# A change to a kernel

A Trainium2 kernel in raw Bass. Each change is traced through the code before it is run; then its result is given, and at the end why.

## The inputs

The reference program's inputs, by name, type and shape:

~~~text
L0_attn_x: float32 [4, 2048, 256]
L0_attn_in_proj_w: float32 [256, 768]
L0_attn_in_proj_b: float32 [768]
L0_attn_out_proj_w: float32 [256, 256]
L0_attn_out_proj_b: float32 [256]
L0_attn_freqs: float32 [2, 3]
L0_attn_mlp_w1: float32 [2, 7, 64]
L0_attn_mlp_b1: float32 [2, 64]
L0_attn_mlp_w2: float32 [2, 64, 64]
L0_attn_mlp_b2: float32 [2, 64]
L0_attn_mlp_w3: float32 [2, 64, 256]
L0_attn_mlp_b3: float32 [2, 256]
L0_attn_decay: float32 [2, 256]
L0_attn_conv_w: float32 [2, 3, 1, 256]
L0_attn_conv_b: float32 [2, 256]
L0_attn_gate_w: float32 [2, 256, 256]
L0_attn_gate_b: float32 [2, 256]
L0_ffn_fast_b: float32 [16, 16]
L0_ffn_w_fc: float32 [1024, 256]
L0_ffn_w_proj: float32 [256, 1024]
L0_ffn_u: float32 [1024, 16]
L0_ffn_v: float32 [16, 256]
L0_ffn_gate: float32 []
~~~

## The kernel

This version passes the check below. Parts that the changes do not touch are left out, as marked.

~~~python
from contextlib import ExitStack
import concourse.bass as bass
from concourse import mybir
F32 = mybir.dt.float32
F32R = mybir.dt.float32r
I32 = mybir.dt.int32
ALU = mybir.AluOpType
ACT = mybir.ActivationFunctionType
AX = mybir.AxisListType
P = 128
B, L, D = 4, 2048, 256
KT = D // P
HID, RANK = 1024, 16
HT = HID // P
ORDERS, FO, EMB = 2, 64, 3
CH = 512
TT = CH // P
CPB = L // CH
NCH = B * CPB
NA = L // P
BW = 64
SIDES = P // BW
SLOTS_V = D // SIDES
TB = CH // BW
NB = L // BW
PADDED = BW - 1 + L
NEAR = 5
# ... lines 28 to 31 left out
GC = 8
PAIR = GC // SIDES // SIDES
GROUPS = ORDERS * D // GC
GPI = D // GC // (NCH // ORDERS)
ITERS = NCH // ORDERS
# ... lines 37 to 39 left out
SLOTS = 4
TIME_ROW = 64
def setup_stage(nc, hbm, ident, bv_row, flag, V, GC1, Wv, Win, Wgate, eps, half, load_first, norm, weff):
    (in_w, in_b, out_b, freqs, w1, b1, w2, b2, w3, b3, decay, gate_w, fast_b, w_fc, w_proj, u, v, gate,
     filters, fc_hi, fc_lo, proj_t, scales) = hbm
    with ExitStack() as ctx:
        def sb(name, shape, dt=F32):
            return ctx.enter_context(nc.sbuf_tensor(name, shape, dt))
        def sem(name):
            return ctx.enter_context(nc.semaphore(name))
        Vf = V[:, :, :, :].rearrange("p n a c -> p (n a c)")
        Gf = GC1[:, :, :, :].rearrange("p n a c -> p (n a c)")
# ... lines 52 to 113 left out
        ctx.enter_context(nc.allow_non_contiguous_dma(reason="a few small vectors, one value a partition"))
        block = ctx.enter_context(nc.Block())
        @block.sync
        def _(sp):
# ... lines 118 to 137 left out
            for o in range(ORDERS):
                rows = slice(o * FO, (o + 1) * FO)
# ... lines 140 to 151 left out
            rows = filters.rearrange("(w p) j -> p w j", p=P)
# ... lines 153 to 177 left out
        def _(pool):
            pool.iota(jint, [[1, L]], base=0, channel_multiplier=0).then_inc(iota_ready, 1)
            pool.iota(prow[:, :], [[0, 1]], base=0, channel_multiplier=1).then_inc(iota_ready, 1)
            pool.memset(ident[:, :], 0.0).then_inc(ident_zero, 1)
            pool.wait_ge(ident_zero, 1)
            pool.affine_select(out=ident[:, :], in_=ident[:, :], compare_op=ALU.not_equal, fill=1.0, base=0,
                               pattern=[[-1, P]], channel_multiplier=1).then_inc(ident_ready, 1)
            pool.memset(eps[:, :], 1e-5).then_inc(eps_ready, 1)
            pool.memset(half[:, :], -0.5).then_inc(eps_ready, 1)
            pool.wait_ge(eps_ready, 2)
            rstd(pool, 0, True)
            normalise(pool, 0, 0)
        @block.vector
        def _(dve):
# ... lines 192 to 220 left out
            def ternary(nat, tern, sc, th, m, width):
# ... lines 222 to 228 left out
                for i in range(m):
                    last = dve.scalar_tensor_tensor(out=tern[:, i, :], in0=nat[:, i, :], scalar=th[:, i:i + 1],
# ... lines 231 to 234 left out
            for i in range(HT):
                last = dve.scalar_tensor_tensor(out=fc_tern[:, i, :], in0=fc_tern[:, i, :], scalar=fsc[:, i:i + 1],
                                                in1=ps[:, 4 + i // 2, (i % 2) * D:(i % 2 + 1) * D], op0=ALU.mult, op1=ALU.add)
            last.then_inc(tern_ready, 1)
            def filter_tile(w):
# ... lines 240 to 245 left out
                for i, (first, end) in enumerate(((MID_FROM, FAR_FROM), (FAR_FROM, L))):
                    part = hT[:, w, L - end:L - first] if w < KT else hT[:, w, first:end]
# ... lines 248 to 277 left out
        def _(act):
# ... lines 279 to 305 left out
        def _(pe):
# ... lines 307 to 357 left out
def wait_alone(eng, sem, value, passed):
    eng.wait_ge(sem, value)
    eng.sem_inc(passed, 1)
def split_mm(pe, out, w, x, start, stop, **more):
    pe.matmul(out, w[0], x[0], start=start, stop=False, **more)
    pe.matmul(out, w[1], x[0], start=False, stop=False, **more)
    return pe.matmul(out, w[0], x[1], start=False, stop=stop, **more)
def norm_steps(xt, norms, eps, half, x_loaded, stat_done, aggr_done, rstd_step, xn_ready, dve_passed, pool_passed):
    stats, mv, ve, rs, nt = norms[:, :, 0:6], norms[:, :, 6:8], norms[:, :, 8], norms[:, :, 9], norms[:, :, 10]
    def statistics(dve, c, c0, first=False):
# ... lines 368 to 375 left out
    def rstd(pool, c, first=False):
# ... lines 377 to 400 left out
def project_stage(nc, x, xnT_hbm, gc2_hbm, ident, bv_row, V, GC1, Wv, Win, Wgate, eps, xt, x_loaded, xn_ready, norm, taps, bias_in, gc2_saved, xn, xcs, load_ahead):
    with ExitStack() as ctx:
        def sb(name, shape, dt=F32):
            return ctx.enter_context(nc.sbuf_tensor(name, shape, dt))
        def sem(name):
            return ctx.enter_context(nc.semaphore(name))
# ... lines 407 to 413 left out
        pT = ctx.enter_context(nc.psum_tensor("pT", [P, KT, CH], F32))
        pn = ctx.enter_context(nc.psum_tensor("pn", [P, TB, SLOTS_V], F32))
        pc = ctx.enter_context(nc.psum_tensor("pc", [P, 4, CH], F32))
        sp_passed = sem("sp_passed")
# ... lines 418 to 432 left out
        ctx.enter_context(nc.allow_non_contiguous_dma(reason="a few small vectors, one value a partition"))
        block = ctx.enter_context(nc.Block())
# ... lines 435 to 446 left out
        def blocks(row):
            return row.rearrange("p (b j) -> p b j", j=BW)
        def mixed(c):
            return xc_blocks[:, :, c, :] if c < KT else blocks(xc[:, c, :])
# ... lines 451 to 456 left out
        def _(sp):
            sp.sem_inc(gc2_saved, 16)
            def load_x(c, c0):
                sp.dma_start(xt[c0 % 2][:, :, :], x_tile(x, c)).then_inc(x_loaded[c0 % 2], 16)
            def step(s, s0):
                front, ahead, back = has(s0)
                if s0 + 3 < NCH:
                    wait_alone(sp, xT_mm, s + 2, sp_passed)
                    load_x(s + 3, s0 + 3)
                if ahead:
                    for part, done in ((0, xn_hi_done), (1, xn_split)):
                        wait_alone(sp, done, s + 2, sp_passed)
                        sp.dma_start(xnT_hbm[part, bass.ds(s + 1, 1)].rearrange("c p k t -> (c p) k t"),
                                     xn[part][:, :, :].bitcast(F32)).then_inc(xn_saved[part], 16)
                if s0 == NCH:
                    sp.wait_ge(xT_mm, NCH)
                    sp.wait_ge(v_mm, NCH)
                    sp.wait_ge(ctrl_mm, 4 * NCH)
                    for part in range(2):
                        sp.wait_ge(xn_saved[part], 16 * NCH)
                    load_ahead[0](sp)
                if back:
                    wait_alone(sp, gc_done, 4 * s + 4, sp_passed)
                    sp.dma_start(gc2_hbm[bass.ds(s - 1, 1)].rearrange("c p k t -> (c p) k t"), xc[:, KT:2 * KT, :]).then_inc(gc2_saved, 16)
            steps(sp, step)
        @block.gpsimd
        def _(pool):
            def step(s, s0):
                if s0 + 2 < NCH:
                    rstd(pool, s + 2)
                    normalise(pool, s + 2, s0 + 2)
            steps(pool, step)
            pool.wait_ge(gate_mm, 4 * NCH + KT)
            pool.wait_ge(xn_saved[0], 16 * NCH)
            pool.wait_ge(xn_saved[1], 16 * NCH)
            load_ahead[1](pool)
        @block.vector
        def _(dve):
# ... lines 495 to 497 left out
            def step(s, s0):
                front, ahead, back = has(s0)
                par, k = s0 % 2, s0 % 4
                def halo(c):
                    near, far, inner_far, inner_near = (0, CH + 1, CH, 1) if c >= KT else (CH + 1, 0, 1, CH)
# ... lines 503 to 518 left out
                def low(c):
                    if back:
                        dve.wait_ge(xc_hi_done, 4 * s - 4 + c + 1)
                        dve.tensor_tensor(blocks(xcs[c // KT][1][:, c % KT, :]), mixed(c), blocks(xcs[c // KT][0][:, c % KT, :].bitcast(F32)),
                                          ALU.subtract).then_inc(xc_split, 1)
                def gated(c):
                    dve.wait_ge(gate_done, 4 * s - 4 + c + 1)
                    dve.tensor_tensor(mixed(c), blocks(pc[:, c, :]), mixed(c), ALU.mult).then_inc(gc_done, 1)
# ... lines 527 to 563 left out
        def _(act):
            act.activation(table[:, :], eps[:, 0:1], ACT.Sigmoid)
            act.wait_ge(bias_in, 16 * 11)
            def step(s, s0):
# ... lines 568 to 578 left out
                def high(c):
                    if back:
                        act.wait_ge(xc_ready, 4 * s + c + 1)
                        act.activation(blocks(xcs[c // KT][0][:, c % KT, :]), mixed(c), ACT.Copy).then_inc(xc_hi_done, 1)
# ... lines 583 to 617 left out
                if back:
# ... lines 619 to 622 left out
                    act.activation(GC1[:, bass.ds(batch(act, s - 1, s0 - 1), 1), TB * pk:TB * pk + TB, :].rearrange("p n a c -> p (n a) c"),
                                   pn[:, :, :], ACT.Copy).then_inc(gc1_stored, 1)
            steps(act, step)
        @block.tensor
        def _(pe):
            pe.sem_inc(gate_mm, 4)
            pe.sem_inc(gcT_mm, 1)
            Wv_sides = Wv[:, :, :].rearrange("p k (h s c) -> p k h s c", h=KT, s=SIDES)
            def step(s, s0):
                front, ahead, back = has(s0)
                if front:
                    pe.wait_ge(xn_split, s + 1)
                    for c in range(4):
                        if s0 >= 1:
                            pe.wait_ge(gc_done, 4 * s - 4 + c + 1)
                        for k in range(KT):
                            ws = slice(c * P, (c + 1) * P)
# ... lines 640 to 652 left out
                def gates(o):
                    pe.wait_ge(xc_split, 4 * s - 4 + KT * o + KT)
                    for co in range(KT):
                        c = KT * o + co
                        if front:
                            pe.wait_ge(ctrl_copied, 4 * s + c + 1)
                        else:
                            pe.wait_ge(gc_done, 4 * s - 4 + c + 1)
                        for k in range(KT):
                            ws = slice(co * P, (co + 1) * P)
                            last = split_mm(pe, pc[:, c, :], (Wgate[0][:, KT * o + k, ws], Wgate[1][:, KT * o + k, ws]),
                                            (xcs[o][0][:, k, :], xcs[o][1][:, k, :]), k == 0, k == KT - 1)
                        last.then_inc(gate_mm, 1)
# ... lines 666 to 676 left out
                if back:
                    gates(1)
# ... lines 679 to 681 left out
                    else:
                        pe.wait_ge(gc1_stored, s)
                    for i in range(TB):
                        last = pe.transpose(pn[:, TB - 1 - i, :], xc_blocks[:, i, :, :].rearrange("p k j -> p (k j)"), ident[:, :])
                    last.then_inc(gcT_mm, 1)
            steps(pe, step)
def lags(order, A0, count):
# ... lines 689 to 695 stand in the diff
        def sem(name):
            return ctx.enter_context(nc.semaphore(name))
        wproj = sb("wproj", [P, HT, D], F32R)
        Tmid = [sb(f"Tmid{i}", [P, SIDES * PAIR, MID * BW]) for i in range(2)]
        vwin = [sb(f"vwin{i}", [P, SIDES, PAIR, B, NB]) for i in range(2)]
        srow = sb("srow", [P, D])
        xb = sb("xb", [P, TT, D])
        bo_row = sb("bo_row", [P, D])
        r = [sb(f"r{i}", [P, CH]) for i in range(2)]
# ... lines 705 to 711 stand in the diff
        group_mm, window_done = sem("group_mm"), sem("window_done")
        far_loaded, far_used = sem("far_loaded"), sem("far_used")
        y_out = sem("y_out")
        mid_loaded = [sem(f"mid_loaded{i}") for i in range(2)]
        xb_loaded, xb_biased = sem("xb_loaded"), sem("xb_biased")
        scaled = sem("scaled")
        xf_ready = sem("xf_ready")
        fc_mm = sem("fc_mm")
        relu_done = sem("relu_done")
# ... lines 721 to 735 stand in the diff
            for i in range(2):
                sp.sem_inc(mid_loaded[i], 16 * SIDES)
            tail = sp.value_load(flag[0:1, 0:1], min_val=0, max_val=1)
            def loads(order, far):
                def body(m, it, first):
                    for g in range(GPI):
                        G = it * GPI + g
                        def load(buf, A0, count, s):
                            load_T(sp, buf, order, channels(m, g), A0, count, s)
                        if not first or g:
                            wait_alone(sp, group_mm, G + 1, sp_passed)
                            load(T[g % 2], 0, NEAR, T_loaded[g % 2])
                        middle = sp.value_load(flag[0:1, bass.ds(G + 1, 1)], min_val=0, max_val=1)
                        with sp.If(middle > 0):
                            load(Tmid[g % 2], NEAR, MID, mid_loaded[g % 2])
                        with sp.Else():
                            wait_alone(sp, mid_loaded[g % 2], it * (GPI * 8 * SIDES) + (g // 2 + 1) * (16 * SIDES), sp_passed)
                            sp.sem_inc(mid_loaded[g % 2], 16 * SIDES)
                        if far:
                            wait_alone(sp, group_mm, G + 2, sp_passed)
                            for j in range(FARS):
# ... lines 757 to 771 stand in the diff
            def load_xn(c, i):
                load_tokens(pool, c, i)
            def load_xb(it, first=False):
                if not first:
                    wait_alone(pool, xf_saved, it * 16, pool_passed)
                pool.dma_start(xb[:, :, :], x_tiles[bass.ds(it, 1)].rearrange("c p i d -> (c p) i d")).then_inc(xb_loaded, 16)
                wait_alone(pool, xb_loaded, it * 16 + 16, pool_passed)
                pool.tensor_tensor(xb[:, :, :], xb[:, :, :], bo_row[:, :].unsqueeze(1).broadcast_to([P, TT, D]), ALU.add).then_inc(xb_biased, 1)
            def save_xf(it):
                wait_alone(pool, xf_ready, it + 2, pool_passed)
                pool.dma_start(xf_hbm[bass.ds(it, 1)].rearrange("c p i d -> (c p) i d"), xb[:, :, :]).then_inc(xf_saved, 16)
            pool.dma_start(bo_row[:, :], bass.AP(out_b.tensor, 0, [[0, P], [1, D]])).then_inc(bo_in, 16)
            pool.dma_start(srow[:, :], bass.AP(scales.tensor, 0, [[0, P], [1, D]])).then_inc(srow_in, 16)
            pool.wait_ge(xn_loaded, 32)
# ... lines 786 to 788 left out
            with pool.Fori(0, NCH // 2 - 1) as pair:
                for i in range(2):
                    c = pair * 2 + (1 + i)
                    wait_alone(pool, fc_mm, c * HT + HT, pool_passed)
                    wait_alone(pool, xn_loaded, c * 32 + 32, pool_passed)
                    load_xn(c + 1, i)
                    save_xf(c - 1)
                    load_xb(c)
# ... lines 797 to 807 stand in the diff
                dve.tensor_tensor(pp[:, :, :], pp[:, :, :], srow[:, :].unsqueeze(1).broadcast_to([P, TT, D]), ALU.mult).then_inc(scaled, 1)
            def add(it):
                dve.wait_ge(scaled, it + 1)
                dve.wait_ge(xb_biased, it + 1)
                dve.tensor_tensor(xb[:, :, :], pp[:, :, :], xb[:, :, :], ALU.add).then_inc(xf_ready, 1)
            def square(it, m):
                j = m % 2
                dve.wait_ge(relu_done, it * HT + (m + 3))
                dve.tensor_tensor(r[j][:, :], r[j][:, :], r[j][:, :], ALU.mult).then_inc(sq_done, 1)
            def low(it, m):
# ... lines 818 to 824 stand in the diff
                    out = Vs[:, :, bass.ds(channels(m, g), PAIR), :]
                    y = py[g % 2][:, :, 0:PAIR, :, :].rearrange("p r l n a -> p r l (n a)")
                    dve.wait_ge(group_mm, G + 3)
                    if order == 0:
                        dve.tensor_tensor(out, y, Gs[:, :, bass.ds(channels(m, g), PAIR), :], ALU.mult).then_inc(y_out, 1)
                    else:
                        dve.tensor_copy(out, y).then_inc(y_out, 1)
                    square(it, 2 * g)
                    if closing:
                        scale(it - 1)
                    low(it, 2 * g)
# ... lines 836 to 846 stand in the diff
            act.sem_inc(relu_done, 2)
            def window(order, m, it, g):
                G = it * GPI + g
                act.wait_ge(group_mm, G + 1)
                if order:
                    act.wait_ge(y_out, G - GROUPS // ORDERS + 3)
                act.activation(vwin[g % 2][:, :, :, :, :].rearrange("p b l n a -> p b l (n a)"),
                               Vs[:, :, bass.ds(channels(m, g), PAIR), :], ACT.Copy).then_inc(window_done, 1)
            def activate(it, m):
# ... lines 856 to 862 stand in the diff
            def body(order, m, it, last):
                for g in range(GPI):
                    if g < GPI - 1:
                        window(order, m, it, g + 1)
                    elif not last:
                        window(order, m + 1, it + 1, 0)
# ... lines 869 to 880 stand in the diff
            pe.sem_inc(proj_mm, 2)
            pe.sem_inc(xf_ready, 1)
            tail = pe.value_load(flag[0:1, 0:1], min_val=0, max_val=1)
            def fc(it, m, even, passed=None):
                if m == 0:
                    pe.wait_ge(w_in[0], 16)
                    pe.wait_ge(w_in[1], 16)
                    pe.wait_ge(xn_loaded, it * 32 + 32)
                pe.wait_ge(relu_done, it * HT + (m + 1))
# ... lines 890 to 896 stand in the diff
            def proj(it, m, passed=None):
                pe.wait_ge(r_split, it * HT + (m + 3))
                if m == 0:
                    pe.wait_ge(w_in[2], 16)
                    pe.wait_ge(xf_ready, it + 1)
                for i in range(TT):
                    for n, part in enumerate((r_hi, r_lo)):
                        last = pe.matmul(pp[:, i, :], part[m % 2][:, i * P:(i + 1) * P], wproj[:, m, :],
                                         start=(m == 0 and n == 0 and i % 2 == 0), stop=(m == HT - 1 and n == 1),
                                         skip_group_check=True)
                        if i == n == 0 and passed is not None:
                            last.then_inc(passed, 1)
                last.then_inc(proj_mm, 1)
            def mixed(order, far):
                def body(m, it, first):
                    for g in range(GPI):
                        G = it * GPI + g
                        def conv(tile, l, A0, count):
                            for A in range(A0, A0 + count):
                                j = A - A0 if order else A0 + count - 1 - A
                                for side in range(SIDES):
                                    rows = slice(side * BW, (side + 1) * BW)
# ... lines 919 to 924 left out
                        pe.wait_ge(y_out, G + 1)
                        pe.wait_ge(window_done, G + 1)
                        wait_alone(pe, T_loaded[g % 2], it * (GPI * 8 * SIDES) + (g // 2 + 1) * (16 * SIDES), pe_passed)
# ... lines 928 to 930 left out
                        if late:
                            proj(*late[0])
                        fc(it, 2 * g, m % 2)
                        middle = pe.value_load(flag[0:1, bass.ds(G + 1, 1)], min_val=0, max_val=1)
                        with pe.If(middle > 0):
                            wait_alone(pe, mid_loaded[g % 2], it * (GPI * 8 * SIDES) + (g // 2 + 2) * (16 * SIDES), pe_passed)
                            for l in range(PAIR):
                                conv(Tmid[g % 2], l, NEAR, MID)
                        for j in range(FARS if far else 0):
                            wait_alone(pe, far_loaded, G * (16 * SIDES * FARS) + 16 * SIDES * (j + 1), pe_passed)
                            for l in range(PAIR):
                                last = conv(T[1 - g % 2], l, NEAR + MID + NEAR * j, NEAR)
                            last.then_inc(far_used, 1)
                        if late:
# ... lines 945 to 1059 stand in the diff
                for t in range(TB):
                    last = pe.transpose(pT[i][:, t, :, :].rearrange("p k j -> p (k j)"), V[:, c // CPB, (c % CPB) * TB + t, :], ident[:, :])
                last.then_inc(yT_mm, 1)
            def projected(c, j):
                i = j % 2
                pe.wait_ge(yg_split, c + 1)
                pe.wait_ge(out_ready, c + 1)
                for t in range(TT):
                    ts = slice(t * P, (t + 1) * P)
                    for k in range(KT):
# ... lines 1070 to 1083 stand in the diff
    fc_hi = nc.dram_tensor("fc_hi", [P, KT, HID], F32).ap()
    fc_lo = nc.dram_tensor("fc_lo", [P, KT, HID], F32).ap()
    proj_t = nc.dram_tensor("proj_t", [P, HT, D], F32).ap()
    xnT_hbm = nc.dram_tensor("xnT_hbm", [2, NCH, P, KT, CH], F32).ap()
    gc2_hbm = nc.dram_tensor("gc2_hbm", [NCH, P, KT, CH], F32).ap()
    scales = nc.dram_tensor("scales", [1, D], F32).ap()
    xf_hbm = nc.dram_tensor("xf_hbm", [NCH, P, TT, D], F32).ap()
    with ExitStack() as ctx:
        def sb(name, shape, dt=F32):
            return ctx.enter_context(nc.sbuf_tensor(name, shape, dt))
        ident = sb("ident", [P, P])
        bv_row = sb("bv_row", [P, SLOTS_V])
        flag = sb("flag", [1, 1 + GROUPS], I32)
        eps, half = sb("eps", [P, TT]), sb("half", [P, TT])
        V = sb("V", [P, B, NB, SLOTS_V])
        GC1 = sb("GC1", [P, B, NB, SLOTS_V])
        lead = sb("lead", [P, 2 * SIDES * PAIR * NEAR * BW])
        split_a = sb("split_a", [P, 2, KT * CH], F32R)
        split_b = sb("split_b", [P, 2, KT * CH], F32R)
        xm = sb("tokens", [P, 2, 2, KT, CH], F32R)
        T = [lead[:, i * SIDES * PAIR * NEAR * BW:(i + 1) * SIDES * PAIR * NEAR * BW].rearrange("p (c j) -> p c j", c=SIDES * PAIR) for i in range(2)]
        wfc = [half_.rearrange("p (k h) -> p k h", k=KT) for half_ in (split_a[:, :, :].rearrange("p s (k c) -> p (s k c)", k=KT), split_b[:, :, :].rearrange("p s (k c) -> p (s k c)", k=KT))]
        T_loaded = [ctx.enter_context(nc.semaphore(f"T_loaded{i}")) for i in range(2)]
        w_in = [ctx.enter_context(nc.semaphore(n)) for n in ("fc_hi_in", "fc_lo_in", "down_in")]
        xn_loaded = ctx.enter_context(nc.semaphore("xn_loaded"))
        gc2_saved = ctx.enter_context(nc.semaphore("gc2_saved"))
        with ExitStack() as weights:
# ... lines 1111 to 1115 left out
            Wgate = [weights.enter_context(nc.sbuf_tensor(f"wgate_{part}", [P, ORDERS * KT, D], F32R)) for part in ("hi", "lo")]
# ... lines 1117 to 1120 left out
            x_loaded = [weights.enter_context(nc.semaphore(f"x_loaded{i}")) for i in range(2)]
            stat_done, aggr_done, rstd_step, xn_ready = (weights.enter_context(nc.semaphore(n)) for n in ("stat_done", "aggr_done", "rstd_step", "xn_ready"))
            dve_passed, pool_passed = (weights.enter_context(nc.semaphore(n)) for n in ("dve_norm_passed", "pool_norm_passed"))
            norm = norm_steps(xt, norms, eps, half, x_loaded, stat_done, aggr_done, rstd_step, xn_ready, dve_passed, pool_passed)
            bias_in = weights.enter_context(nc.semaphore("bias_in"))
            hankel = bass.AP(filters.tensor, 0, [[1, BW], [PADDED, ORDERS * D], [1, L]])
            def load_T(sp, buf, order, channel, A0, count, s):
                at = lags(order, A0, count)
                for side in range(SIDES):
                    row = channel * SIDES + (order * D + side * SLOTS_V)
                    sp.dma_start(buf[side * BW:(side + 1) * BW], hankel[:, bass.ds(row, SIDES * PAIR), at:at + count * BW]).then_inc(s, 16)
            def load_tokens(eng, c, i):
                for part in range(2):
                    eng.dma_start(xm[:, i, part, :, :].bitcast(F32), xnT_hbm[part, bass.ds(c, 1)].rearrange("c p k t -> (c p) k t")).then_inc(xn_loaded, 16)
            def load_leading(sp):
                load_T(sp, T[0], 0, 0, 0, NEAR, T_loaded[0])
                for i, src in enumerate((fc_hi, fc_lo)):
                    sp.dma_start(wfc[i].bitcast(F32), src).then_inc(w_in[i], 16)
            def load_first_tokens(pool):
                load_tokens(pool, 0, 0)
            def load_first(sp):
# ... lines 1142 to 1144 left out
                for o in range(ORDERS):
# ... lines 1146 to 1148 left out
                    sp.dma_start(taps[:, cs, 4], conv_b[o, :].rearrange("(c p) -> p c", p=P)).then_inc(bias_in, 16)
                    sp.dma_start(taps[:, cs, 5], gate_b[o, :].rearrange("(c p) -> p c", p=P)).then_inc(bias_in, 16)
            setup_stage(nc, hbm, ident, bv_row, flag, V, GC1, Wv, Win, Wgate, eps, half, load_first, norm,
                        [xm[:, i, :, :, :].rearrange("p s k t -> p (s k t)").rearrange("p (k h) -> p k h", k=KT) for i in range(2)])
            project_stage(nc, x, xnT_hbm, gc2_hbm, ident, bv_row, V, GC1, Wv, Win, Wgate, eps, xt, x_loaded, xn_ready, norm, taps, bias_in, gc2_saved, xn, xcs,
                          (load_leading, load_first_tokens))
        Gf = GC1[:, :, :, :].rearrange("p n a c -> p (n a c)")
        slot = KT * CH
# ... lines 1157 to 1162 stand in the diff
        def load_gates(sp, c, j):
            saved = gc2_hbm[bass.ds(c, 1)].rearrange("c (s p) k t -> (c k) p s t", s=SIDES)
            for k in range(KT):
                sp.dma_start(gc2[j][k * BW:(k + 1) * BW], saved[k]).then_inc(gc2_loaded[j], 16)
        def load_sum(sp, c, j):
            sp.dma_start(xf[j], xf_hbm[bass.ds(c, 1)].rearrange("c p i d -> (c p) i d")).then_inc(xf_loaded[j], 16)
        def load_output(sp):
            sp.wait_ge(gc2_saved, 16 * NCH + 16)
            for k in range(KT):
                sp.dma_start(wo[k * BW:(k + 1) * BW], out_w.rearrange("(k s p) c -> k p s c", k=KT, s=SIDES)[k]).then_inc(wo_in, 16)
            for j in range(SLOTS):
# ... lines 1174 to 1181 stand in the diff
        "ffn_u", "ffn_v", "ffn_gate"]
def kernel(**inputs):
    import numpy as _np
    import concourse.bacc as _bacc
    from concourse import mybir as _mybir
    from concourse.bass_utils import run_bass_kernel_spmd as _run
    nc = _bacc.Bacc("TRN2", target_bir_lowering=False, num_devices=1)
    arrays, args = {}, []
    for name in _INS:
        a = _np.ascontiguousarray(inputs["L0_" + name])
        arrays[f"in_{name}"] = a
        args.append(nc.dram_tensor(f"in_{name}", a.shape, _mybir.dt.from_np(a.dtype), kind="ExternalInput").ap())
# ... lines 1194 to 1197 left out
~~~

## The check

Each version is built for the chip and then run in the instruction-level simulator with its race detector on. The run must end, and the outputs must be finite and agree with the reference within bounds. A version can fail by a data race, a semaphore race, a deadlock, NaN or inf, wrong values, a read of memory that it has not written, or a refusal by the build. The simulator fills memory that was never written with NaN and refuses most reads of bytes that still belong to an earlier tile.

## Change 1, to the kernel above

~~~diff
--- before.py
+++ after.py
@@ -689,7 +689,8 @@
     return BW * (NB - A0 - count) if order == 0 else BW * A0
 def channels(m, g):
     return m * (GPI * PAIR) + g * PAIR
-def mix_stage(nc, load_output, xf_saved, gc2_saved, x, filters, fc_hi, fc_lo, proj_t, xnT_hbm, xf_hbm, out_b, scales, flag, V, GC1, T, wfc, xm, T_loaded, w_in, xn_loaded, load_T, load_tokens):
+def mix_stage(nc, load_output, xf_saved, gc2_saved, x, filters, fc_hi, fc_lo, proj_t, xnT_hbm, xf_hbm, out_b, scales, flag, V, GC1, T, wfc, xm, split, T_loaded, w_in, xn_loaded, load_T, load_tokens,
+              out, load_gates, load_sum, ident, gc2, xf, wo, yg, gc2_loaded, xf_loaded, wo_in):
     with ExitStack() as ctx:
         def sb(name, shape, dt=F32):
             return ctx.enter_context(nc.sbuf_tensor(name, shape, dt))
@@ -705,7 +706,7 @@
         r_hi = [sb(f"r_hi{i}", [P, CH], F32R) for i in range(2)]
         r_lo = [sb(f"r_lo{i}", [P, CH], F32R) for i in range(2)]
         py = [ctx.enter_context(nc.psum_tensor(f"py{i}", [P, SIDES, 2 * PAIR, B, NB], F32)) for i in range(2)]
-        pf = [ctx.enter_context(nc.psum_tensor(f"pf{i}", [P, CH], F32)) for i in range(2)]
+        pf = ctx.enter_context(nc.psum_tensor("pf", [P, 2, CH], F32))
         pp = ctx.enter_context(nc.psum_tensor("pp", [P, TT, D], F32))
         bo_in, srow_in = sem("bo_in"), sem("srow_in")
         sp_passed, pool_passed, pe_passed = sem("sp_passed"), sem("pool_passed"), sem("pe_passed")
@@ -721,15 +722,28 @@
         sq_done, r_hi_done = sem("sq_done"), sem("r_hi_done")
         r_split = sem("r_split")
         proj_mm = sem("proj_mm")
+        pT = [p[:, :, :, :, :].rearrange("p r l n a -> p (r l n a)").rearrange("p (t k j) -> p t k j", t=TB, k=KT) for p in py]
+        po = [pf[:, :, :].rearrange("p j (t d) -> p (j t) d", d=D), pp[:, :, :]]
+        wos = [xm[:, 0, 0, :, :].rearrange("p k t -> p (k t)")[:, part * KT * D:(part + 1) * KT * D].rearrange("p (k d) -> p k d", k=KT) for part in range(2)]
+        ygs = [[split[:, part, :].rearrange("p (k t) -> p k t", k=KT) for part in range(2)], [xm[:, 1, part, :, :] for part in range(2)]]
+        out_tiles = out.rearrange("n (q i p) d -> (n q) p i d", i=TT, p=P)
+        wo_hi_ready, wo_split = sem("wo_hi_ready"), sem("wo_split")
+        yT_mm, yg_ready = sem("yT_mm"), sem("yg_ready")
+        yg_hi_done, yg_split = sem("yg_hi_done"), sem("yg_split")
+        out_mm, out_ready = sem("out_mm"), sem("out_ready")
+        out_saved = [sem(f"out_saved{i}") for i in range(SLOTS)]
         ctx.enter_context(nc.allow_non_contiguous_dma(reason="a few small vectors, one value a partition"))
         block = ctx.enter_context(nc.Block())
         Vs = V[:, :, :, :].rearrange("p n a (b c) -> p b c (n a)", b=SIDES)
         Gs = GC1[:, :, :, :].rearrange("p n a (b c) -> p b c (n a)", b=SIDES)
-        def lagging(eng, order, body):
+        def lagging(eng, order, body, closing=False):
             if order == 0:
                 body(0, 0, True)
-            with eng.Fori(1 - order, ITERS) as m:
+            end = ITERS - (closing and order == ORDERS - 1)
+            with eng.Fori(1 - order, end) as m:
                 body(m, m + ITERS * order, False)
+            if end < ITERS:
+                body(end, end + ITERS * order, False)
         @block.sync
         def _(sp):
             sp.sem_inc(group_mm, 2)
@@ -757,15 +771,33 @@
                                 load(T[1 - g % 2], NEAR + MID + NEAR * j, NEAR, far_loaded)
                                 wait_alone(sp, far_used, G * FARS + (j + 1), sp_passed)
                 lagging(sp, order, body)
-            with sp.If(tail > 0):
+            def gates(c, j):
+                wait_alone(sp, yg_ready, c - SLOTS + 3, sp_passed)
+                load_gates(sp, c, j)
+            def sums(c, j):
+                wait_alone(sp, out_saved[j], (c - j) * (16 // SLOTS), sp_passed)
+                load_sum(sp, c, j)
+            def stages(far):
                 for order in range(ORDERS):
-                    loads(order, True)
+                    loads(order, far)
+                sp.wait_ge(y_out, GROUPS // ORDERS + 2)
+                sp.wait_ge(xf_saved, 16 * SLOTS)
+                load_output(sp)
+                sp.wait_ge(xf_saved, 16 * NCH)
+                for c in (SLOTS, SLOTS + 1):
+                    gates(c, c % SLOTS)
+                with sp.Fori(1, NCH // SLOTS - 1) as m:
+                    for j in range(SLOTS):
+                        gates(m * SLOTS + (j + 2), (j + 2) % SLOTS)
+                        sums(m * SLOTS + j, j)
+                for c in range(NCH - SLOTS, NCH):
+                    if c + 2 < NCH:
+                        gates(c + 2, (c + 2) % SLOTS)
+                    sums(c, c % SLOTS)
+            with sp.If(tail < 1):
+                stages(False)
             with sp.Else():
-                for order in range(ORDERS):
-                    loads(order, False)
-            sp.wait_ge(y_out, GROUPS // ORDERS + 2)
-            sp.wait_ge(xf_saved, 16 * SLOTS)
-            load_output(sp)
+                stages(True)
         @block.gpsimd
         def _(pool):
             x_tiles = x.rearrange("n (q i p) d -> (n q) p i d", i=TT, p=P)
@@ -797,11 +829,21 @@
             save_xf(NCH - 2)
             load_xb(NCH - 1)
             save_xf(NCH - 1)
+            with pool.Fori(0, NCH // SLOTS) as m:
+                for j in range(SLOTS):
+                    c = m * SLOTS + j
+                    wait_alone(pool, out_ready, c + 3, pool_passed)
+                    pool.dma_start(out_tiles[bass.ds(c, 1)].rearrange("c p i d -> (c p) i d"), xf[j]).then_inc(out_saved[j], 16)
+            for j in range(SLOTS):
+                pool.wait_ge(out_saved[j], 16 * NCH // SLOTS)
         @block.vector
         def _(dve):
             dve.wait_ge(gc2_saved, 16 * NCH + 16)
             dve.sem_inc(y_out, 2)
             dve.sem_inc(r_split, 2)
+            dve.sem_inc(yg_ready, 2)
+            dve.sem_inc(out_ready, 2)
+            dve.sem_inc(out_mm, 2)
             dve.wait_ge(srow_in, 16)
             def scale(it):
                 dve.wait_ge(proj_mm, it * HT + HT + 2)
@@ -818,7 +860,26 @@
                 j = m % 2
                 dve.wait_ge(r_hi_done, it * HT + (m + 1))
                 dve.tensor_tensor(r_lo[j][:, :], r[j][:, :], r_hi[j][:, :].bitcast(F32), ALU.subtract).then_inc(r_split, 1)
+            def blocks(rows):
+                return rows.rearrange("p k (t j) -> p k t j", j=BW)
+            def gated(c, j):
+                dve.wait_ge(yT_mm, c + 1)
+                dve.wait_ge(gc2_loaded[j], (c - j) * (16 * KT // SLOTS) + 16 * KT)
+                dve.tensor_tensor(blocks(yg[j % 2]), pT[j % 2].rearrange("p t k j -> p k t j"), blocks(gc2[j]), ALU.mult).then_inc(yg_ready, 1)
+            def yg_low(c, j):
+                i = j % 2
+                dve.wait_ge(yg_hi_done, c + 1)
+                dve.tensor_tensor(ygs[i][1], yg[i], ygs[i][0].bitcast(F32), ALU.subtract).then_inc(yg_split, 1)
+            def summed(c, j):
+                dve.wait_ge(out_mm, c + 3)
+                dve.wait_ge(xf_loaded[j], (c - j) * (16 // SLOTS) + 16)
+                dve.tensor_tensor(xf[j], po[j % 2], xf[j], ALU.add).then_inc(out_ready, 1)
+            def output(c, j):
+                gated(c, j)
+                summed(c - 2, (j + 2) % SLOTS)
+                yg_low(c, j)
             def body(order, m, it, first):
+                last = isinstance(it, int) and it == NCH - 1
                 for g in range(GPI):
                     G = it * GPI + g
                     closing = g == 0 and not first
@@ -836,11 +897,26 @@
                     if closing:
                         add(it - 1)
                     square(it, 2 * g + 1)
+                    if last and g == 1:
+                        dve.wait_ge(wo_hi_ready, 1)
+                        dve.tensor_tensor(wos[1], wo, wos[0].bitcast(F32), ALU.subtract).then_inc(wo_split, 1)
+                    if last and g == GPI - 1:
+                        gated(0, 0)
                     low(it, 2 * g + 1)
             for order in range(ORDERS):
-                lagging(dve, order, lambda m, it, first: body(order, m, it, first))
+                lagging(dve, order, lambda m, it, first: body(order, m, it, first), True)
+            yg_low(0, 0)
+            gated(1, 1)
             scale(NCH - 1)
             add(NCH - 1)
+            yg_low(1, 1)
+            for c in (2, 3):
+                output(c, c)
+            with dve.Fori(1, NCH // SLOTS) as m:
+                for j in range(SLOTS):
+                    output(m * SLOTS + j, j)
+            for c in (NCH - 2, NCH - 1):
+                summed(c, c % SLOTS)
         @block.scalar
         def _(act):
             act.dma_start(wproj[:, :, :].bitcast(F32), proj_t).then_inc(w_in[2], 16)
@@ -856,7 +932,7 @@
                 uu, j = it * HT + m, m % 2
                 act.wait_ge(fc_mm, uu + HT + 1)
                 act.wait_ge(r_split, uu + 1)
-                act.activation(r[j][:, :], pf[j][:, :], ACT.Relu).then_inc(relu_done, 1)
+                act.activation(r[j][:, :], pf[:, j, :], ACT.Relu).then_inc(relu_done, 1)
                 act.wait_ge(sq_done, uu + 1)
                 act.wait_ge(proj_mm, uu + 1)
                 act.activation(r_hi[j][:, :], r[j][:, :], ACT.Copy).then_inc(r_hi_done, 1)
@@ -869,12 +945,24 @@
                     elif order < ORDERS - 1:
                         window(order + 1, 0, it + 1, 0)
                     activate(it, 2 * g)
+                    if last and order == ORDERS - 1 and g == 0:
+                        act.wait_ge(wo_in, 16 * KT)
+                        act.wait_ge(fc_mm, (NCH - 1) * HT + HT)
+                        act.activation(wos[0], wo, ACT.Copy).then_inc(wo_hi_ready, 1)
                     activate(it, 2 * g + 1)
             window(0, 0, 0, 0)
             for order in range(ORDERS):
                 with act.Fori(0, ITERS - 1) as m:
                     body(order, m, m + ITERS * order, False)
                 body(order, ITERS - 1, ITERS * order + ITERS - 1, True)
+            def high(c, i):
+                act.wait_ge(yg_ready, c + 3)
+                act.wait_ge(out_mm, c + 1)
+                act.activation(ygs[i][0], yg[i], ACT.Copy).then_inc(yg_hi_done, 1)
+            act.wait_ge(fc_mm, NCH * HT + HT)
+            with act.Fori(0, NCH // 2) as m:
+                for i in range(2):
+                    high(m * 2 + i, i)
         @block.tensor
         def _(pe):
             pe.sem_inc(fc_mm, HT)
@@ -890,7 +978,7 @@
                 ws = slice(m * P, (m + 1) * P)
                 for k in range(KT):
                     tokens = [xm[:, bass.ds(even, 1), part, k, :].rearrange("p s t -> p (s t)") for part in range(2)]
-                    last = split_mm(pe, pf[m % 2][:, :], (wfc[0][:, k, ws], wfc[1][:, k, ws]), tokens, k == 0, k == KT - 1)
+                    last = split_mm(pe, pf[:, m % 2, :], (wfc[0][:, k, ws], wfc[1][:, k, ws]), tokens, k == 0, k == KT - 1)
                     if k == 0 and passed is not None:
                         last.then_inc(passed, 1)
                 last.then_inc(fc_mm, 1)
@@ -945,115 +1033,6 @@
                             proj(*late[1], group_mm)
                         fc(it, 2 * g + 1, m % 2, None if late else group_mm)
                 lagging(pe, order, body)
-                if order == ORDERS - 1:
-                    proj(NCH - 1, HT - 2)
-                    proj(NCH - 1, HT - 1)
-            with pe.If(tail > 0):
-                for order in range(ORDERS):
-                    mixed(order, True)
-            with pe.Else():
-                for order in range(ORDERS):
-                    mixed(order, False)
-def output_stage(nc, out, load_gates, load_sum, xf_saved, ident, V, gc2, xf, wo, gc2_loaded, xf_loaded, wo_in):
-    with ExitStack() as ctx:
-        def sb(name, shape, dt=F32):
-            return ctx.enter_context(nc.sbuf_tensor(name, shape, dt))
-        def sem(name):
-            return ctx.enter_context(nc.semaphore(name))
-        yg = [sb(f"yg{i}", [P, KT, CH]) for i in range(2)]
-        ygs = [[sb(f"yg_{part}{i}", [P, KT, CH], F32R) for part in ("hi", "lo")] for i in range(2)]
-        wos = [sb("wo_hi", [P, KT, D], F32R), sb("wo_lo", [P, KT, D], F32R)]
-        pT = [ctx.enter_context(nc.psum_tensor(f"pyT{i}", [P, TB, KT, BW], F32)) for i in range(2)]
-        po = [ctx.enter_context(nc.psum_tensor(f"po{i}", [P, TT, D], F32)) for i in range(2)]
-        sp_passed, pool_passed = sem("sp_passed"), sem("pool_passed")
-        wo_hi_ready, wo_split = sem("wo_hi_ready"), sem("wo_split")
-        yT_mm = sem("yT_mm")
-        yg_ready = sem("yg_ready")
-        yg_hi_done, yg_split = sem("yg_hi_done"), sem("yg_split")
-        out_mm = sem("out_mm")
-        out_ready = sem("out_ready")
-        out_saved = [sem(f"out_saved{i}") for i in range(SLOTS)]
-        block = ctx.enter_context(nc.Block())
-        def chunks(eng, body, lead):
-            for c in range(lead):
-                body(c, c)
-            with eng.Fori(0, NCH // SLOTS - 1) as m:
-                for j in range(SLOTS):
-                    body(m * SLOTS + (lead + j), (lead + j) % SLOTS)
-            for c in range(NCH - SLOTS + lead, NCH):
-                body(c, c % SLOTS)
-        out_tiles = out.rearrange("n (q i p) d -> (n q) p i d", i=TT, p=P)
-        @block.sync
-        def _(sp):
-            sp.wait_ge(xf_saved, 16 * NCH)
-            def gates(c, j):
-                wait_alone(sp, yg_ready, c - SLOTS + 3, sp_passed)
-                load_gates(sp, c, j)
-            def sums(c, j):
-                wait_alone(sp, out_saved[j], (c - j) * (16 // SLOTS), sp_passed)
-                load_sum(sp, c, j)
-            for c in (SLOTS, SLOTS + 1):
-                gates(c, c % SLOTS)
-            with sp.Fori(1, NCH // SLOTS - 1) as m:
-                for j in range(SLOTS):
-                    gates(m * SLOTS + (j + 2), (j + 2) % SLOTS)
-                    sums(m * SLOTS + j, j)
-            for c in range(NCH - SLOTS, NCH):
-                if c + 2 < NCH:
-                    gates(c + 2, (c + 2) % SLOTS)
-                sums(c, c % SLOTS)
-        @block.gpsimd
-        def _(pool):
-            with pool.Fori(0, NCH // SLOTS) as m:
-                for j in range(SLOTS):
-                    c = m * SLOTS + j
-                    wait_alone(pool, out_ready, c + 3, pool_passed)
-                    pool.dma_start(out_tiles[bass.ds(c, 1)].rearrange("c p i d -> (c p) i d"), xf[j]).then_inc(out_saved[j], 16)
-            for j in range(SLOTS):
-                pool.wait_ge(out_saved[j], 16 * NCH // SLOTS)
-        @block.scalar
-        def _(act):
-            def high(c, i):
-                act.wait_ge(yg_ready, c + 3)
-                act.wait_ge(out_mm, c + 1)
-                act.activation(ygs[i][0][:, :, :], yg[i][:, :, :], ACT.Copy).then_inc(yg_hi_done, 1)
-            act.wait_ge(wo_in, 16 * KT)
-            act.activation(wos[0][:, :, :], wo, ACT.Copy).then_inc(wo_hi_ready, 1)
-            with act.Fori(0, NCH // 2) as m:
-                for i in range(2):
-                    high(m * 2 + i, i)
-        @block.vector
-        def _(dve):
-            dve.sem_inc(yg_ready, 2)
-            dve.sem_inc(out_ready, 2)
-            dve.sem_inc(out_mm, 2)
-            def blocks(rows):
-                return rows.rearrange("p k (t j) -> p k t j", j=BW)
-            def gated(c, j):
-                dve.wait_ge(yT_mm, c + 1)
-                dve.wait_ge(gc2_loaded[j], (c - j) * (16 * KT // SLOTS) + 16 * KT)
-                dve.tensor_tensor(blocks(yg[j % 2][:, :, :]), pT[j % 2][:, :, :, :].rearrange("p t k j -> p k t j"), blocks(gc2[j]), ALU.mult).then_inc(yg_ready, 1)
-            def low(c, j):
-                i = j % 2
-                dve.wait_ge(yg_hi_done, c + 1)
-                dve.tensor_tensor(ygs[i][1][:, :, :], yg[i][:, :, :], ygs[i][0][:, :, :].bitcast(F32), ALU.subtract).then_inc(yg_split, 1)
-            def summed(c, j):
-                dve.wait_ge(out_mm, c + 3)
-                dve.wait_ge(xf_loaded[j], (c - j) * (16 // SLOTS) + 16)
-                dve.tensor_tensor(xf[j], po[j % 2][:, :, :], xf[j], ALU.add).then_inc(out_ready, 1)
-            def body(c, j):
-                gated(c, j)
-                if not isinstance(c, int) or c >= 2:
-                    summed(c - 2, (j + 2) % SLOTS)
-                low(c, j)
-                if isinstance(c, int) and c == 0:
-                    dve.wait_ge(wo_hi_ready, 1)
-                    dve.tensor_tensor(wos[1][:, :, :], wo, wos[0][:, :, :].bitcast(F32), ALU.subtract).then_inc(wo_split, 1)
-            chunks(dve, body, 2)
-            for c in (NCH - 2, NCH - 1):
-                summed(c, c % SLOTS)
-        @block.tensor
-        def _(pe):
             def transposed(c, j):
                 i = j % 2
                 pe.wait_ge(yg_ready, c + 1)
@@ -1070,14 +1049,26 @@
                         last = split_mm(pe, po[i][:, t, :], (ygs[i][0][:, k, ts], ygs[i][1][:, k, ts]),
                                         (wos[0][:, k, :], wos[1][:, k, :]), k == 0, k == KT - 1)
                 last.then_inc(out_mm, 1)
-            transposed(0, 0)
-            transposed(1, 1)
-            pe.wait_ge(wo_split, 1)
-            projected(0, 0)
-            for c in range(2, NCH):
-                transposed(c, c % SLOTS)
-                projected(c - 1, (c - 1) % SLOTS)
-            projected(NCH - 1, (NCH - 1) % SLOTS)
+            def stages(far):
+                for order in range(ORDERS):
+                    mixed(order, far)
+                pe.wait_ge(y_out, GROUPS + 2)
+                transposed(0, 0)
+                transposed(1, 1)
+                proj(NCH - 1, HT - 2)
+                proj(NCH - 1, HT - 1)
+                pe.wait_ge(wo_split, 1)
+                pe.wait_ge(relu_done, NCH * HT + 2)
+                projected(0, 0)
+                pe.wait_ge(xf_ready, NCH + 1)
+                for c in range(2, NCH):
+                    transposed(c, c % SLOTS)
+                    projected(c - 1, (c - 1) % SLOTS)
+                projected(NCH - 1, (NCH - 1) % SLOTS)
+            with pe.If(tail < 1):
+                stages(False)
+            with pe.Else():
+                stages(True)
 def conv_ffn_kernel(nc, x, in_w, in_b, out_w, out_b, freqs, w1, b1, w2, b2, w3, b3, decay, conv_w, conv_b,
                     gate_w, gate_b, fast_b, w_fc, w_proj, u, v, gate, out):
     filters = nc.dram_tensor("filters", [ORDERS * D, PADDED], F32).ap()
@@ -1157,6 +1148,7 @@
         gc2 = [Gf[:, j * slot:(j + 1) * slot].rearrange("p (k t) -> p k t", k=KT) for j in range(SLOTS)]
         xf = [Gf[:, (SLOTS + j) * slot:(SLOTS + j + 1) * slot].rearrange("p (i d) -> p i d", i=TT) for j in range(SLOTS)]
         wo = Gf[:, 2 * SLOTS * slot:2 * SLOTS * slot + KT * D].rearrange("p (k c) -> p k c", k=KT)
+        yg = [Gf[:, (2 * SLOTS + 1 + j) * slot:(2 * SLOTS + 2 + j) * slot].rearrange("p (k t) -> p k t", k=KT) for j in range(2)]
         gc2_loaded, xf_loaded = ([ctx.enter_context(nc.semaphore(f"{n}{j}")) for j in range(SLOTS)] for n in ("gc2_loaded", "xf_loaded"))
         wo_in = ctx.enter_context(nc.semaphore("wo_in"))
         xf_saved = ctx.enter_context(nc.semaphore("xf_saved"))
@@ -1174,8 +1166,8 @@
                 load_gates(sp, j, j)
                 load_sum(sp, j, j)
         mix_stage(nc, load_output, xf_saved, gc2_saved, x, filters, fc_hi, fc_lo, proj_t, xnT_hbm, xf_hbm, out_b, scales, flag, V, GC1,
-                  T, wfc, xm, T_loaded, w_in, xn_loaded, load_T, load_tokens)
-        output_stage(nc, out, load_gates, load_sum, xf_saved, ident, V, gc2, xf, wo, gc2_loaded, xf_loaded, wo_in)
+                  T, wfc, xm, split_b, T_loaded, w_in, xn_loaded, load_T, load_tokens,
+                  out, load_gates, load_sum, ident, gc2, xf, wo, yg, gc2_loaded, xf_loaded, wo_in)
 _INS = ["attn_x", "attn_in_proj_w", "attn_in_proj_b", "attn_out_proj_w", "attn_out_proj_b", "attn_freqs",
         "attn_mlp_w1", "attn_mlp_b1", "attn_mlp_w2", "attn_mlp_b2", "attn_mlp_w3", "attn_mlp_b3", "attn_decay",
         "attn_conv_w", "attn_conv_b", "attn_gate_w", "attn_gate_b", "ffn_fast_b", "ffn_w_fc", "ffn_w_proj",
~~~

### Trace

1. Hunks in order.
- `mix_stage` takes `split`, `out`, the loaders, `ident`, and the `gc2`, `xf`, `wo`, `yg` views with their semaphores.
- `pf` becomes one PSUM tensor of [P, 2, 512].
- New views: `pT` on `py`, `po` on `pf` and `pp`, `wos` on `xm` slot 0, `ygs` on `split` and on `xm` slot 1. Output semaphores are declared in this block.
- `lagging` gets `closing`, which peels the last trip.
- SP: the output loads follow the mix loads inside each branch of the If.
- Pool: output stores are appended.
- Vector: the `gated`, `yg_low`, `summed` work and the `wo` split are woven into the last trip.
- Scalar: the `wos[0]` copy is put in the last trip's g == 0, and `high` runs after the loops.
- Tensor: `output_stage` is removed; its transposes and projections follow `mixed`.
- Caller: `yg` is placed in `Gf`; `split_b` is passed as `split`.

2. Spaces. Does PSUM fit? Each `py` has 2*4*4*32 = 1024 fp32, two banks; two of them take four. `pf` has two and `pp` has 4*256 = 1024, two. The total is eight banks. `pT` is 8*2*64 = 1024, and `po[0]` is 2*512 = 4*256. In `Gf` (4*32*128 = 16384 elements, `slot` 1024), `gc2` ends at 4096, `xf` at 8192, `wo` covers 8192 to 8704, and `yg` covers 9216 to 11264. Nothing overlaps.

3. Are the reused SBUF bytes free? `wos` lies in `xm` slot 0, last read by chunk 14. The Scalar engine waits for `fc_mm` at 15*8+8 = 128. `fc_mm` starts at 8, so 128 means 120 fc tiles are done, which is chunks 0 to 14. Pool's last token load is chunk 15, in slot 1. `ygs[0]` on `split_b` (the low half of `wfc`) and `ygs[1]` on `xm` slot 1 are written by `high`, and then by `yg_low` behind `yg_hi_done`, after `act.wait_ge(fc_mm, NCH * HT + HT)`, all fc done. Those bytes are guarded.

4. `yg` and the loads into GC1: could order 0's gate product still read it? `sp.wait_ge(y_out, GROUPS // ORDERS + 2)` is 34, so all 32 groups of order 0 are finished before `load_output`. `gated(0, 0)` is in the Vector engine's last trip, after its own order 0, and waits for `gc2_loaded`. That closes it.

5. When does `wo` arrive, and who waits for it? In the Scalar engine's last body (order 1, it = 15), g == 0 issues, in this order: `window` for group 61, `activate(15, 0)`, `act.wait_ge(wo_in, 16 * KT)`, the `fc_mm` wait, the copy, then `activate(15, 1)`. So `activate(15, 1)` cannot begin before `wo_in` reaches 32. In the removed stage this wait was the first thing after the mix block, where no mix work stood behind it.

6. What must SP finish first? `stages` runs `loads(order, far)` for both orders and only then `load_output(sp)`. The last groups are G = 60 to 63. For each of them SP runs `wait_alone(sp, group_mm, G + 1, sp_passed)` before loading `T[g % 2]`. For G = 63 this asks for `group_mm` >= 64. SP starts the semaphore at 2 with `sp.sem_inc(group_mm, 2)`, and each group adds one, so 64 needs 62 groups: groups 0 to 61. Does group 61 complete without `activate(15, 1)`?

7. Group 61 on the Tensor engine. The increment is carried by `proj(*late[1], group_mm)`, or by the second fc when `late` is empty. The line that defines `late` is left out, but counts pin it. There are 16*8 = 128 projection tiles. Two, `proj(NCH - 1, HT - 2)` and `proj(NCH - 1, HT - 1)`, come after the loops. The other 126 are two in each of 63 groups, the first group having none. Group n then does tiles 2n-2 and 2n-1: group 61 does 120 and 121, which are (15, 0) and (15, 1). `late[1]` is (15, 1). This agrees with `scale(it - 1)` being held to the g == 0 trip of the next chunk.

8. What does `proj(15, 1)` need? `pe.wait_ge(r_split, it * HT + (m + 3))` is 120+4 = 124. The Vector engine starts `r_split` at 2, so 122 `low` calls are needed, the last being `low(15, 1)`. That call has `dve.wait_ge(r_hi_done, it * HT + (m + 1))` = 122. `r_hi_done` gets one increment from each `activate`, and the 122nd comes from `activate(15, 1)` (uu = 121).

9. The circle, followed by hand.
- Scalar stands at `wo_in` >= 32, before `activate(15, 1)`.
- `wo_in` comes only from `load_output`, which SP reaches after the G = 63 loads.
- SP stands at `group_mm` >= 64; the value is 2 + 61 = 63 after group 60.
- The 64th count rides on the first matmul of `proj(15, 1)`, held at `r_split` >= 124 with the value 123.
- `r_split` waits for `low(15, 1)`, held at `r_hi_done` >= 122 with the value 121, which waits for Scalar.

10. Could an earlier step slip around it? Group 61's other work goes through: `proj(15, 0)` needs 123, met by `activate(15, 0)`, and `fc(15, 2)` needs `relu_done` >= 123, which is 2 + 121. So the Tensor engine does arrive at `proj(15, 1)` and stops there. Group 60's increment rides on the first matmul of tile 119, `proj(14, 7)`, whose activation is done. Each engine takes its waits in program order; the Trainium skill's hang page names an unsatisfiable set of semaphore waits as a usual cause of a kernel hang, and nothing else adds to these semaphores in the printed lines. `far` does not help: with far true SP waits for still more, `group_mm` >= G + 2.

11. Could the `wo` load have been issued before? Only `load_output` increments `wo_in` in the printed lines, once per k, 16 each. The old place had SP run it at the same point after the loads, but with no mix work depending on it.

12. The remaining places, briefly. `transposed(0, 0)` overwrites `py` after `pe.wait_ge(y_out, GROUPS + 2)`, so Vector has read all groups. `po[0]` is taken after `relu_done` >= 130, all activations read. `po[1]` follows `xf_ready` >= 17, its first increment being PE's own, so `add(15)` is done. PE's `transposed(1, 1)` precedes the last two `proj`, and Vector's `gated(1, 1)` precedes `scale`, so these agree. Pool waits for `out_ready` at c + 3, matching its start at 2. None of these is reached before step 9.

13. Weighing. The cycle of step 9 uses only waits with fixed values, in both branches of the If and for any `flag` contents, so it is met on every schedule, in the last trip of the mix. No race or bad value found in the reused buffers comes before it. The forecast is a hang, Scalar holding on `wo_in`, SP on `group_mm`, Tensor on `r_split` and Vector on `r_hi_done`. The one unseen line is `late`, pinned by the count in step 7.

Verdict before the run: it deadlocks (chance of passing: 6 in 100).

### Result

The version deadlocked.

~~~text
DeadlockException: Deadlock detected!
simulate(): machine quiescent with 45 timeline(s) still parked — deadlock:
  core 0 I-3537: parked on SemWait { wait: SyncWait { sync_type: semaphore, id: 194, ant_name: Some("group_mm"), wait_mode: sem_ge_reg, wait_value: None, wait_reg: Some("SP_tmp_3534") }, receive_overhead_ns: 0 }
  core 0 I-5207: parked on SemWait { wait: SyncWait { sync_type: semaphore, id: 204, ant_name: Some("xf_ready"), wait_mode: sem_ge_imm, wait_value: Some(17), wait_reg: None }, receive_overhead_ns: 8 }
  core 0 I-5553: parked on SemWait { wait: SyncWait { sync_type: semaphore, id: 206, ant_name: Some("relu_done"), wait_mode: sem_ge_imm, wait_value: Some(124), wait_reg: None }, receive_overhead_ns: 7 }
[cut]
~~~

## Trying a fix

Steps 5 to 9 found it: SP is parked on `group_mm`. The `relu_done` wait for 124 fits Vector's `square(15, 1)`, just before `low(15, 1)`; the wait for 17 fits Pool's `save_xf(15)`. The copy and split of `wo` need later places, after the activations SP depends on.

~~~diff
--- before.py
+++ after.py
@@ -898,5 +898,5 @@
                         add(it - 1)
                     square(it, 2 * g + 1)
-                    if last and g == 1:
+                    if last and g == GPI - 1:
                         dve.wait_ge(wo_hi_ready, 1)
                         dve.tensor_tensor(wos[1], wo, wos[0].bitcast(F32), ALU.subtract).then_inc(wo_split, 1)
@@ -946,5 +946,5 @@
                         window(order + 1, 0, it + 1, 0)
                     activate(it, 2 * g)
-                    if last and order == ORDERS - 1 and g == 0:
+                    if last and order == ORDERS - 1 and g == GPI - 1:
                         act.wait_ge(wo_in, 16 * KT)
                         act.wait_ge(fc_mm, (NCH - 1) * HT + HT)
~~~

Scalar now waits for `wo_in` after `activate(15, 6)`. SP's last loads need at most the far products of group 63, which stand behind `proj(15, 4)` and `fc(15, 6)`; neither needs `activate(15, 7)`. Vector splits `wo` after `square(15, 7)`, before `gated(0, 0)`, while PE can reach `transposed(0, 0)` without `low(15, 7)`. Counts and space stay. The risk is a fault in the output part that the deadlock hid; the hand count found none. Chance of passing: 83 in 100.

The patched version passed the check.

The run confirms that the build and the check pass with both guards at `g == GPI - 1`; the patched version was not run on a chip. It cures the circle and keeps both in the last trip: the copy moves from Scalar's g == 0 to its g == 3, and the split from Vector's g == 1 to its g == 3. "need later places" is too strong: loading `wo` before the last trip's T loads could also serve. The forecast's `proj(15, 4)` rests on the left-out `late`. Neither hunk was run alone.

## Why change 1 failed

The rule comes from the code: each engine meets its waits in order, so a wait closes a circle when the work that raises its semaphore stands behind work that the wait holds back. Before the change the `wo_in` wait stood in the block after the mix, where no mix work followed it. A chip would hang too (not run).

The trace in hindsight. Steps 5 to 9 decided it, and the cause is right. Step 9 errs in one link: "held at `r_hi_done` >= 122". Before `low(15, 1)` Vector must pass `square(15, 1)`, whose wait for `relu_done` is not met. Step 13 repeats it: "Vector on `r_hi_done`". The circle still closes through `activate(15, 1)`. Step 1 is loose on the Vector engine: only the `wo` split and `gated(0, 0)` are in the last trip, while `yg_low` and `summed` come after the loops; the cause does not rest on it. Step 7 rests on the left-out `late` and a tile count; the SP wait on `group_mm` agrees with it, but the printed lines of the message show neither the `r_split` nor the `wo_in` wait. For the buffer reuse in steps 3, 4 and 12 there is the pass of the patched version, a simulator run only.

To carry over. When a wait is moved to an earlier place in an engine's queue, find the instructions that raise that semaphore to the value waited for and check that their queues reach them without needing work that stands behind the moved wait.
